# A change to a kernel

A Trainium2 kernel in raw Bass. Each change is traced through the code before it is run; then its result is given, and at the end why.

## The inputs

The reference program's inputs, by name, type and shape:

~~~text
x: float32 [8, 112, 256]
ctx_1024: float32 [8, 375, 256]
mask_BxS2_ff1: float32 [8, 375]
L0_xattn_Wq: float32 [256, 256]
L0_xattn_bq: float32 [256]
L0_xattn_Wk: float32 [256, 256]
L0_xattn_bk: float32 [256]
L0_xattn_Wv: float32 [256, 256]
L0_xattn_bv: float32 [256]
L0_xattn_Wo: float32 [256, 256]
L0_xattn_bo: float32 [256]
L0_ffn_Wg: float32 [256, 8]
L0_ffn_W1: float32 [8, 256, 1024]
L0_ffn_b1: float32 [8, 1024]
L0_ffn_W2: float32 [8, 1024, 256]
L0_ffn_b2: float32 [8, 256]
L1_xattn_Wq: float32 [256, 256]
L1_xattn_bq: float32 [256]
L1_xattn_Wk: float32 [256, 256]
L1_xattn_bk: float32 [256]
L1_xattn_Wv: float32 [256, 256]
L1_xattn_bv: float32 [256]
L1_ffn_W1: float32 [1024, 256]
L1_ffn_b1: float32 [1024]
L1_ffn_W2: float32 [256, 1024]
L1_ffn_b2: float32 [256]
L1_ffn_scale: float32 []
~~~

## The kernel

This version passes the check below. Parts that the changes do not touch are left out, as marked.

~~~python
from contextlib import ExitStack
import numpy as np
import concourse.bass as bass
from concourse import mybir
ALU = mybir.AluOpType
ACT = mybir.ActivationFunctionType
F32 = mybir.dt.float32
BF16 = mybir.dt.bfloat16
I32 = mybir.dt.int32
AX = mybir.AxisListType
P = 128
NB, S, D = 8, 112, 256
S2, KC = 375, 125
NKC = S2 // KC
DT = D // P
H, DK = 16, 16
E, F = 8, 1024
FT = F // P
CAP = NB * S // E
T = NB * S
EPS = 1e-5
HG = 4
UNITS = NKC * (H // HG)
VW = DK + 1
ROWS = 6 * DK
Q_PIECES = (0, 1, 2, 0, 1, 0)
K_PIECES = (0, 1, 0, 1, 0, 2)
RING = 4
PIPE = {
# ... lines 30 to 42 left out
FIRST_K = 3
POOL_K = 2
QW, QCHUNKS, FIRST_Q = 2 * S, NB // 2, 2
Q_UNITS = {7: "QX", 10: "QP", 11: "QS"}
MAX_FROM = 6
POOL_J = 1
GATHER_AHEAD = 3
AT_STEPS = NB + 5
FFN_AT = 8
CTX_FILL = {"C2": 1, "C3": 1, "C4": 4, "C5": 1, "C6": 2}
CTX_BEFORE_EXPERTS = 10
def steps():
    for i in range(-2, NB + 2):
        for u in range(UNITS):
            yield i, u
def max_heads(i, u):
    at = UNITS * i + u - MAX_FROM + 2 * UNITS
    for m in range(at * H // UNITS, (at + 1) * H // UNITS):
        if 0 <= m < NB * H:
            yield divmod(m, H)
def extras(i, u):
    for stage, behind in PIPE[u]:
        first = {"K": FIRST_K, "S": POOL_K, "V": 1}.get(stage[0], 0)
        if first <= i - behind < NB:
            yield stage, i - behind
    if u in Q_UNITS and FIRST_Q <= i + 3 < QCHUNKS:
        yield Q_UNITS[u], i + 3
def combined_in(i):
    return {0: (1, 2), 4: (6, 7)}.get(i, (i + 2,) if i < 4 else ())
# ... lines 72 to 80 left out
MOMENTS, ROWS_DONE = norm_orders()
def build(nc, A):
    out = A["out"]
    with ExitStack() as ctx:
        def sb(name, shape, dt=F32):
            return ctx.enter_context(nc.sbuf_tensor(name, shape, dt))
        def sem(name):
            return ctx.enter_context(nc.semaphore(name))
        k_dram = nc.dram_tensor("k_pieces_dram", (NB, 3, DT * P, S2), BF16).ap()
        q_dram = nc.dram_tensor("q_pieces_dram", (3, DT * P, T), BF16).ap()
        xg_dram = nc.dram_tensor("expert_in_dram", (2 * T, D), F32).ap()
        even_dram = nc.dram_tensor("even_rows_dram", (NB, 2, 4, D), F32).ap()
        eo_dram = nc.dram_tensor("expert_out_dram", (T, D), F32).ap()
        ctxT = sb("ctxT", [P, DT, NB * S2])
        xres = sb("xres", [S, NB, D])
        xn = sb("xn", [S, NB, D])
        xT = sb("xT", [P, DT, T])
        w_in = sb("w_in", [P, 4, DT, D])
# ... lines 99 to 103 left out
        fb1col = sb("fb1col", [P, FT])
# ... lines 105 to 116 left out
        def cut(region, n):
            a = at[0]
            at[0] += n
            assert at[0] <= region.shape[1], (at[0], region.shape)
            return region[:, a:a + n]
# ... lines 122 to 124 left out
        w1f = cut(stackf, DT * F).rearrange("p (k f) -> p k f", k=DT)
        w2f = cut(stackf, FT * D).rearrange("p (f o) -> p f o", f=FT)
# ... lines 127 to 155 left out
        stage = ring[:, 2:4, :].rearrange("p a n -> p (a n)")
# ... lines 157 to 167 left out
        late = ring[:, :, :].rearrange("p a n -> p (a n)")
# ... lines 169 to 174 left out
        maskr = cut(late, NB * S2).rearrange("p (b k) -> p b k", b=NB)
        assert at[0] <= ring.shape[2]
        sc = [cut(late, S2) for _ in range(2)]
        pr = [cut(late, S2) for _ in range(2)]
        pT1 = [cut(late, NKC * S).rearrange("p (c s) -> p c s", c=NKC) for _ in range(2)]
        sm1 = cut(late, 4 * NB).rearrange("p (b j) -> p b j", j=4)
        gT = [cut(late, FT * S).rearrange("p (f s) -> p f s", f=FT) for _ in range(2)]
        at_late = at[0]
        at[0] = 0
        ctx_flat = ctxT[:, :, :].rearrange("p k t -> p (k t)")
        w1b1 = cut(ctx_flat, DT * F).rearrange("p (k f) -> p k f", k=DT)
        w2b1 = cut(ctx_flat, FT * D).rearrange("p (f o) -> p f o", f=FT)
        at[0] = at_late
        def w2_part(w, m, j):
            return w.rearrange("p (r m) (j o) -> p m j r o", m=DT, j=4)[:, m, j]
        w1b = [cut(late, DT * F).rearrange("p (k f) -> p k f", k=DT), w1b1]
        w2b = [w2b0, w2b1]
        even1 = [cut(late, 4 * D).rearrange("p (j d) -> p j d", j=4) for _ in range(2)]
        even2 = [cut(late, 4 * D).rearrange("p (j d) -> p j d", j=4) for _ in range(2)]
        odd = [cut(late, DT * 8).rearrange("p (k j) -> p k j", k=DT) for _ in range(2)]
        outs = [cut(late, D) for _ in range(2)]
        scale_t = sb("scale_t", [P, 1])
        ps = ctx.enter_context(nc.psum_tensor("ps", [P, 8, 512], F32))
        def bank(n):
            return ps[:, n, :]
        filled = [sem(f"bank{n}_filled") for n in range(8)]
        drained = [sem(f"bank{n}_drained") for n in range(8)]
        fills, drains = [0] * 8, [0] * 8
        place = {}
        def filled_at(key):
            n, c, _ = place[key]
            return filled[n], c
        def drained_at(key):
            n, _, c = place[key]
            return drained[n], c
        ld = {n: sem(f"loaded_{n}") for n in
              ("wq", "wk", "wv", "wo", "bias", "wg", "b1", "rows",
               "at1w", "at1rows", "ffnw", "mask", "ffnb1", "scale")}
# ... lines 213 to 247 left out
        mask_ready = sem("mask_terms_ready")
        at_ready = sem("second_scores_ready")
        exp_ready = sem("second_probs_ready")
        xbv_ready = sem("x_plus_bv_ready")
        xb2_ready = sem("x_plus_b2_ready")
        even_written = [sem(f"even_rows_written{n}") for n in range(2)]
        ld_even1 = [sem(f"even_rows_for_w1_loaded{n}") for n in range(2)]
        ld_even2 = [sem(f"even_rows_for_w2_loaded{n}") for n in range(2)]
        w1_ready = sem("w1_of_batch_ready")
        w2_ready = sem("w2_of_batch_ready")
        w2_pool_ready = sem("w2_of_batch_ready_by_gpsimd")
        gelu_ready = sem("gelu_ready")
        stored = [sem(f"out_stored{n}") for n in range(2)]
        dve = sem("dve_step")
        acts = sem("act_step")
# ... lines 263 to 265 left out
        def _(pe):
            def open_bank(key, n, fill=1):
                if drains[n]:
                    pe.wait_ge(drained[n], drains[n])
                fills[n] += fill
                drains[n] += 1
                place[key] = (n, fills[n], drains[n])
                return bank(n)
            def read(key):
                pe.wait_ge(*drained_at(key))
            ring_bank = [0]
            def next_bank(banks):
                ring_bank[0] += 1
                return banks[ring_bank[0] % len(banks)]
            def transpose_x(key, b, n):
                o = open_bank((key, b), n)[:, 0:DT * S].rearrange("p (k s) -> p k s", k=DT)
                for k in range(DT):
                    mm = pe.transpose(o[:, k, :], xn[:, b, k * P:(k + 1) * P], ident[0:S, 0:S])
                mm.then_inc(filled[n], 1)
            def project_k(b, ms, banks):
                pe.wait_ge(ld_ctx[b], 16)
# ... lines 287 to 293 left out
            def turn_x(c, banks):
                pe.wait_ge(xn_ready, 2 * (c + 1))
                for b in (2 * c, 2 * c + 1):
                    transpose_x("XT1", b, next_bank(banks))
# ... lines 298 to 307 left out
            def values(b, c):
                n = next_bank((6, 7))
                o = open_bank(("V", b, c), n)
                for k in range(DT):
                    mm = pe.matmul(o[0:KC, 0:D], ctxT[:, k, b * S2 + c * KC:b * S2 + (c + 1) * KC],
                                   w_in[:, 2, k, :], start=k == 0, stop=k == DT - 1)
                mm.then_inc(filled[n], 1)
# ... lines 315 to 328 left out
            def row_max(b, h):
                n = 2 + h % 2
                o = open_bank(("MX", b, h), n)
                pe.matmul(o[0:S, 0:S2], qstack[0:ROWS, h, b * S:(b + 1) * S], kstack[b % 3][0:ROWS, h, :],
                          start=True, stop=True).then_inc(filled[n], 1)
# ... lines 334 to 451 left out
            def expert_rows(e):
                n = 6 + e % 2
                pe.wait_ge(xe_loaded[e // 4], 16)
                transpose_x("XE", e, n)
# ... lines 456 to 505 left out
            def attend(stage, b):
                s = b % 2
                if stage == 0:
                    pe.wait_ge(xn_ready, ROWS_DONE[3, b])
                    transpose_x("XT3", b, 0)
                elif stage == 1:
                    if b == 0:
                        read("WQK")
                        read("WQKB")
                    read(("XT3", b))
                    o = open_bank(("QK", b), 1)
                    for m in range(DT):
                        for k in range(DT):
                            pe.matmul(o[:, m * S:(m + 1) * S], wqk[:, k, m * P:(m + 1) * P],
                                      xT[:, k, b * S:(b + 1) * S], start=k == 0, stop=k == DT - 1)
                    for k in range(DT):
                        mm = pe.matmul(o[0:S, 2 * S:2 * S + 1], xT[:, k, b * S:(b + 1) * S],
                                       qk_bias[:, DT + k:DT + k + 1], start=k == 0, stop=k == DT - 1)
                    mm.then_inc(filled[1], 1)
                elif stage == 2:
                    read(("QK", b))
                    o = open_bank(("S1", b), 2 + s)
                    for k in range(DT):
                        mm = pe.matmul(o[0:S, 0:S2], qkT[s][:, k, :], ctxT[:, k, b * S2:(b + 1) * S2],
                                       start=k == 0, stop=k == DT - 1)
                    mm.then_inc(filled[2 + s], 1)
                elif stage == 3:
                    pe.wait_ge(exp_ready, b + 1)
                    o = open_bank(("PT", b), 4)
                    for c in range(NKC):
                        mm = pe.transpose(o[0:KC, c * S:(c + 1) * S], pr[s][0:S, c * KC:(c + 1) * KC],
                                          ident[0:S, 0:S])
                    mm.then_inc(filled[4], 1)
                elif stage == 4:
                    read(("PT", b))
                    for c in range(NKC):
                        read(("CV", NKC * b + c))
                    o = open_bank(("O1", b), 6)
                    for c in range(NKC):
                        mm = pe.matmul(o[0:S, 0:D], pT1[s][0:KC, c, :], ctxV[0:KC, NKC * b + c, :],
                                       start=c == 0, stop=c == NKC - 1)
                    mm.then_inc(filled[6], 1)
                elif stage == 5:
                    pe.wait_ge(xn_ready, ROWS_DONE[4, b])
                    transpose_x("XT4", b, 7)
            def ffn(stage, b):
                s = b % 2
                if stage == 1:
                    read(("XT4", b))
                    pe.wait_ge(w1_ready, b + 1)
                    for half in range(2):
                        n = 2 * s + half
                        o = open_bank(("F1", b, half), n)
                        for f in range(4):
                            ft = 4 * half + f
                            for k in range(DT):
                                mm = pe.matmul(o[:, f * S:(f + 1) * S], w1b[s][:, k, ft * P:(ft + 1) * P],
                                               xT[:, k, b * S:(b + 1) * S], start=k == 0, stop=k == DT - 1)
                        mm.then_inc(filled[n], 1)
                elif stage == 2:
                    pe.wait_ge(gelu_ready, FT * (b + 1))
                    pe.wait_ge(w2_ready, b + 1)
                    pe.wait_ge(w2_pool_ready, b + 1)
                    n = 4 + s
                    o = open_bank(("F2", b), n)
                    for ft in range(FT):
                        mm = pe.matmul(o[0:S, 0:D], gT[s][:, ft, :], w2b[s][:, ft, :],
                                       start=ft == 0, stop=ft == FT - 1)
                    mm.then_inc(filled[n], 1)
            for i in range(FFN_AT + NB + 2):
                for stage in (4, 2, 3, 1, 0):
                    if 0 <= i - stage < NB:
                        attend(stage, i - stage)
                for stage in (1, 2):
                    if 0 <= i - FFN_AT - stage < NB:
                        ffn(stage, i - FFN_AT - stage)
                if 0 <= i - 5 < NB:
                    attend(5, i - 5)
        @block.scalar
        def _(act):
            n_act = [0]
            def step(ins):
                n_act[0] += 1
                ins.then_inc(acts, 1)
                act.wait_ge(acts, n_act[0])
            def full(key):
                act.wait_ge(*filled_at(key))
                return bank(place[key][0]), drained[place[key][0]]
            act.dma_start(w_in[:, 1, :, :], A["L0_xattn_Wk"].rearrange("(k p) n -> p k n", p=P)).then_inc(ld["wk"], 16)
            act.dma_start(w_in[:, 0, :, :], A["L0_xattn_Wq"].rearrange("(k p) n -> p k n", p=P)).then_inc(ld["wq"], 16)
            act.dma_start(bcol[:, :, :], A["bias_columns"]).then_inc(ld["bias"], 16)
            act.dma_start(w_in[:, 2, :, :], A["L0_xattn_Wv"].rearrange("(k p) n -> p k n", p=P)).then_inc(ld["wv"], 16)
            act.dma_start(w_in[:, 3, :, :], A["L0_xattn_Wo"].rearrange("(k p) n -> p k n", p=P)).then_inc(ld["wo"], 16)
            act.dma_start(wg[:, :, :], A["L0_ffn_Wg"].rearrange("(k p) n -> p k n", p=P)).then_inc(ld["wg"], 16)
            act.dma_start(browL0[:, :], A["L0_xattn_bo"].partition_broadcast(S)).then_inc(ld["rows"], 16)
            act.dma_start(b1col[:, :, :], A["L0_ffn_b1"]).then_inc(ld["b1"], 16)
            act.dma_start(fb1col[:, :], A["L1_ffn_b1"]).then_inc(ld["ffnb1"], 16)
            def copy_xT(key, b):
                o, free = full((key, b))
                act.activation(xT[:, :, b * S:(b + 1) * S], o[:, 0:DT * S].rearrange("p (k s) -> p k s", k=DT),
                               ACT.Copy).then_inc(free, 1)
            def split_k(b, ms):
                if b >= 2:
# ... lines 609 to 617 left out
                for m in range(DT):
                    act.wait_ge(*drained_at(("K", b, m)))
                act.activation(kp[b % 2][:, 0, :, :], kt[b % 2][:, :, :], ACT.Copy).then_inc(k_high, 1)
            def split_q(c):
# ... lines 622 to 632 left out
            def copy_chunk(c):
                for b in (2 * c, 2 * c + 1):
                    copy_xT("XT1", b)
            def copy_v(b, c):
                if c == 0 and b >= 2:
                    act.wait_ge(pv_units, UNITS * (b - 1))
                o, free = full(("V", b, c))
                act.activation(vones[b % 2][0:KC, c, :, 0:DK],
                               o[0:KC, 0:D].rearrange("p (h w) -> p h w", h=H), ACT.Copy).then_inc(free, 1)
# ... lines 642 to 650 left out
            def exps(b, u):
                w = UNITS * b + u
                o, free = full(("ST", b, u))
                if w >= 3:
                    act.wait_ge(pv_units, w - 2)
                act.activation(pT[w % 3][0:KC, :], o[0:KC, 0:HG * S], ACT.Exp, scale=DK ** -0.5).then_inc(free, 1)
# ... lines 657 to 692 left out
            def copy_context_values(n):
                for _ in range(n):
                    t = chunks_done[0]
                    chunks_done[0] += 1
                    o, free = full(("CV", t))
                    act.activation(ctxV[0:KC, t, :], o[0:KC, 0:D], ACT.Copy).then_inc(free, 1)
# ... lines 699 to 722 left out
            def attend(stage, b):
                s = b % 2
                if stage == 0:
                    copy_xT("XT3", b)
                elif stage == 1:
                    if b == 0:
                        act.wait_ge(*drained_at("WQKB"))
                    if b >= 2:
                        act.wait_ge(*drained_at(("S1", b - 2)))
                    o, free = full(("QK", b))
                    act.activation(tq[s][0:S, :], o[0:S, 2 * S:2 * S + 1], ACT.Identity, bias=bqbk[0:S, :])
                    for m in range(DT):
                        ins = act.activation(qkT[s][:, m, :], o[:, m * S:(m + 1) * S], ACT.Identity,
                                             bias=qk_bias[:, m:m + 1])
                    ins.then_inc(free, 1)
                elif stage == 2:
                    act.wait_ge(at_ready, b + 1)
                    if b >= 2:
                        act.wait_ge(*filled_at(("PT", b - 2)))
                    act.activation(pr[s][0:S, :], sc[s][0:S, :], ACT.Exp, bias=sm1[0:S, b, 1:2],
                                   scale=DK ** -0.5, accum_out=sm1[0:S, b, 2:3]).then_inc(exp_ready, 1)
                elif stage == 3:
                    o, free = full(("PT", b))
                    if b >= 2:
                        act.wait_ge(*filled_at(("O1", b - 2)))
                    act.activation(pT1[s][0:KC, :, :], o[0:KC, 0:NKC * S].rearrange("p (c s) -> p c s", c=NKC),
                                   ACT.Copy).then_inc(free, 1)
                elif stage == 5:
                    copy_xT("XT4", b)
            def gelu(b):
                if b == 0:
                    act.wait_ge(ld["ffnb1"], 16)
                if b >= 2:
                    act.wait_ge(*filled_at(("F2", b - 2)))
                for half in range(2):
                    o, free = full(("F1", b, half))
                    for f in range(4):
                        ft = 4 * half + f
                        act.activation(gT[b % 2][:, ft, :], o[:, f * S:(f + 1) * S], ACT.Gelu,
                                       bias=fb1col[:, ft:ft + 1]).then_inc(gelu_ready, 1)
                    act.wait_ge(gelu_ready, FT * b + 4 * half + 4)
                    act.sem_inc(free, 1)
            o, free = full("WQK")
            act.activation(wqk[:, :, :], o[:, 0:DT * D].rearrange("p (k e) -> p k e", k=DT), ACT.Copy)\
               .then_inc(free, 1)
            o, free = full("WQKB")
            act.activation(qk_bias[:, :], o[:, 0:2 * DT], ACT.Copy)
            act.activation(bqbk[0:S, :], o[0:S, 2 * DT:2 * DT + 1], ACT.Copy).then_inc(free, 1)
            copy_context_values(NB * NKC - chunks_done[0])
            for i in range(FFN_AT + NB + 1):
                for stage in (3, 1, 2, 0):
                    if 0 <= i - stage < NB:
                        attend(stage, i - stage)
                if 0 <= i - FFN_AT - 1 < NB:
                    gelu(i - FFN_AT - 1)
                if 0 <= i - 5 < NB:
                    attend(5, i - 5)
        @block.vector
        def _(v):
            n_dve = [0]
            def step(ins):
                n_dve[0] += 1
                ins.then_inc(dve, 1)
                v.wait_ge(dve, n_dve[0])
            def full(key):
                v.wait_ge(*filled_at(key))
                return bank(place[key][0]), drained[place[key][0]]
            def drained_by_me(key):
                v.wait_ge(*drained_at(key))
            def moments(b):
                step(v.bn_stats(stats[:, b, :], xres[:, b, :]))
                step(v.bn_aggr(mv[:, b, :], stats[:, b, :]))
                v.tensor_scalar(veps[:, b:b + 1], mv[:, b, 1:2], EPS, None, ALU.add).then_inc(var_ready, 1)
            def normalise(norm, b):
                v.wait_ge(rstd_ready, MOMENTS[norm, b])
                v.tensor_scalar(xn[:, b, :], xres[:, b, :], mv[:, b, 0:1], rstd[:, b:b + 1],
                                ALU.subtract, ALU.mult).then_inc(xn_ready, 1)
            def split_k(b):
                v.wait_ge(k_high, b + 1)
                step(v.tensor_tensor(kr[:, :, :], kt[b % 2][:, :, :], kp[b % 2][:, 0, :, :], ALU.subtract))
                step(v.tensor_copy(kp[b % 2][:, 1, :, :], kr[:, :, :]))
                v.tensor_tensor(kp[b % 2][:, 2, :, :], kr[:, :, :], kp[b % 2][:, 1, :, :], ALU.subtract)\
                 .then_inc(k_split, 1)
                v.wait_ge(k_split, b + 1)
# ... lines 807 to 835 left out
            def row_max(b, h):
                o, free = full(("MX", b, h))
                v.tensor_reduce(mneg[:, b % 2, h:h + 1], o[0:S, 0:S2], AX.X, ALU.max, negate=True).then_inc(free, 1)
# ... lines 839 to 913 left out
            def finish(e):
                o, free = full(("DN", e))
                v.wait_ge(ld_b2[e % 2], 16 * (e // 2 + 1))
                if e >= 2:
                    v.wait_ge(eo_stored[e % 2], 16 * (e // 2))
                v.tensor_tensor(eo[e % 2][:, :], o[0:S, 0:D], b2row[e % 2][:, :], ALU.add).then_inc(free, 1)
            for e in range(E):
# ... lines 921 to 923 left out
                for f in range(4):
                    ins = v.tensor_scalar(hid[e % 2][:, 4 + f, :], o[:, f * S:(f + 1) * S],
                                          b1col[:, e, 4 + f:5 + f], 0.0, ALU.add, ALU.max)
                ins.then_inc(free, 1)
                if e:
                    finish(e - 1)
            finish(E - 1)
            def combine(b):
                v.wait_ge(got_rows[b], 16)
                step(v.scalar_tensor_tensor(xres[:, b, :], xn[:, b, :], gate[:, b:b + 1], xres[:, b, :],
                                            ALU.mult, ALU.add))
                moments(b)
            def attend(stage, b):
                s = b % 2
                if stage == 2:
                    o, free = full(("S1", b))
                    v.wait_ge(mask_ready, b + 1)
                    if b >= 2:
                        v.wait_ge(exp_ready, b - 1)
                    v.scalar_tensor_tensor(sc[s][0:S, :], o[0:S, 0:S2], tq[s][0:S, :], maskr[0:S, b, :],
                                           ALU.add, ALU.add).then_inc(free, 1)
                    drained_by_me(("S1", b))
                    step(v.tensor_reduce(sm1[0:S, b, 0:1], sc[s][0:S, :], AX.X, ALU.max, negate=True))
                    v.tensor_scalar(sm1[0:S, b, 1:2], sm1[0:S, b, 0:1], DK ** -0.5, None, ALU.mult)\
                     .then_inc(at_ready, 1)
                elif stage == 4:
                    v.wait_ge(exp_ready, b + 1)
                    step(v.reciprocal(sm1[0:S, b, 3:4], sm1[0:S, b, 2:3]))
                    o, free = full(("O1", b))
                    v.wait_ge(xbv_ready, b + 1)
                    v.scalar_tensor_tensor(xres[:, b, :], o[0:S, 0:D], sm1[0:S, b, 3:4], xres[:, b, :],
                                           ALU.mult, ALU.add).then_inc(free, 1)
                    drained_by_me(("O1", b))
                    moments(b)
            def add_rank_one(which, b):
                s = b % 2
                if which == 1:
                    if b == 0:
                        v.wait_ge(ld["scale"], 16)
                        v.wait_ge(ld["ffnw"], 32)
                    if b >= 2:
                        v.wait_ge(w2_ready, b - 1)
                        v.wait_ge(w2_pool_ready, b - 1)
                        for half in range(2):
                            v.wait_ge(*filled_at(("F1", b - 2, half)))
                    drained_by_me(("XT4", b))
                    step(v.tensor_scalar(odd[s][:, :, :], xT[:, :, b * S + 2:b * S + 18:2], scale_t[:, :], None,
                                         ALU.mult))
                    v.wait_ge(ld_even1[s], 16 * (b // 2 + 1))
                    for k in range(DT):
                        for j in range(4):
                            ins = v.scalar_tensor_tensor(w1b[s][:, k, j * D:(j + 1) * D], even1[s][:, j, :],
                                                         odd[s][:, k, j:j + 1], w1f[:, k, j * D:(j + 1) * D],
                                                         ALU.mult, ALU.add)
                    ins.then_inc(w1_ready, 1)
                else:
                    if b >= 2:
                        v.wait_ge(*filled_at(("F2", b - 2)))
                    v.wait_ge(ld_even2[s], 16 * (b // 2 + 1))
                    for m in range(DT):
                        for j in range(4 - POOL_J):
                            ins = v.scalar_tensor_tensor(w2_part(w2b[s], m, j),
                                                         even2[s][:, j, :].rearrange("p (o r) -> p r o", r=4),
                                                         odd[s][:, m, 4 + j:5 + j], w2_part(w2f, m, j),
                                                         ALU.mult, ALU.add)
                    ins.then_inc(w2_ready, 1)
            def finish_ffn(b):
                o, free = full(("F2", b))
                v.wait_ge(xb2_ready, b + 1)
                if b >= 2:
                    v.wait_ge(stored[b % 2], 16 * (b // 2))
                v.tensor_tensor(outs[b % 2][0:S, :], o[0:S, 0:D], xres[:, b, :], ALU.add).then_inc(free, 1)
            combine(0)
            for i in range(FFN_AT + NB + 2):
                if 0 <= i - 5 < NB:
                    normalise(4, i - 5)
                if i < NB:
                    normalise(3, i)
                for b in combined_in(i):
                    combine(b)
                for stage in (4, 2):
                    if 0 <= i - stage < NB:
                        attend(stage, i - stage)
                j = i - FFN_AT
                if 0 <= j < NB:
                    add_rank_one(1, j)
                if 0 <= j - 1 < NB:
                    add_rank_one(2, j - 1)
                if 0 <= j - 2 < NB:
                    finish_ffn(j - 2)
        @block.gpsimd
        def _(g):
            n_pool = [0]
            def step(ins):
                n_pool[0] += 1
                ins.then_inc(pools, 1)
                g.wait_ge(pools, n_pool[0])
            def root(norm, b):
                g.wait_ge(var_ready, MOMENTS[norm, b])
                g.tensor_tensor(rstd[:, b:b + 1], veps[:, b:b + 1], neghalf[:, b:b + 1], ALU.pow)\
                 .then_inc(rstd_ready, 1)
            def diagonal(ap, base, pattern, cm):
                step(g.affine_select(out=ap, in_=ap, compare_op=ALU.not_equal, fill=1.0, base=base,
                                     pattern=pattern, channel_multiplier=cm))
# ... lines 1028 to 1052 left out
            for i, u in steps():
                for stage, b in extras(i, u):
# ... lines 1055 to 1065 left out
                    elif stage == "D6":
# ... lines 1067 to 1069 left out
                        g.indirect_dma_start(out=xg_dram, out_offset=bass.IndirectOffsetOnAxis(
                            ap=idx_put[:, b:b + 1], axis=0), in_=xn[:, b, :], in_offset=None).then_inc(put, 16)
            g.wait_ge(ld["mask"], 16)
            for b in range(NB):
# ... lines 1074 to 1077 left out
            def plus(b, r, s):
                g.tensor_tensor(xres[:, b, :], xres[:, b, :], browL1[:, r, :], ALU.add).then_inc(s, 1)
            for i in range(NB + GATHER_AHEAD):
                if i < NB:
# ... lines 1082 to 1087 left out
                    g.wait_ge(ld["at1rows"], 32)
                if GATHER_AHEAD + 2 <= i < GATHER_AHEAD + 7:
                    g.wait_ge(xn_ready, ROWS_DONE[3, i - GATHER_AHEAD - 2])
                    plus(i - GATHER_AHEAD - 2, 0, xbv_ready)
            def add_rank_one(b):
                s = b % 2
                g.wait_ge(w1_ready, b + 1)
                if b >= 2:
                    g.wait_ge(*filled_at(("F2", b - 2)))
                g.wait_ge(ld_even2[s], 16 * (b // 2 + 1))
                parts = [(m, j) for m in range(DT) for j in range(4 - POOL_J, 4)]
                for m, j in parts:
                    ins = g.tensor_scalar(w2_part(w2b[s], m, j), even2[s][:, j, :].rearrange("p (o r) -> p r o", r=4),
                                          odd[s][:, m, 4 + j:5 + j], None, ALU.mult)
                step(ins)
                for m, j in parts:
                    ins = g.tensor_tensor(w2_part(w2b[s], m, j), w2_part(w2b[s], m, j), w2_part(w2f, m, j), ALU.add)
                ins.then_inc(w2_pool_ready, 1)
            for i in range(FFN_AT + NB + 1):
                if 5 <= i < NB:
                    g.wait_ge(xn_ready, ROWS_DONE[3, i])
                    plus(i, 0, xbv_ready)
                if 0 <= i - 4 < NB:
                    root(4, i - 4)
                if 0 <= i - 5 < NB:
                    g.wait_ge(xn_ready, ROWS_DONE[4, i - 5])
                    plus(i - 5, 1, xb2_ready)
                if 0 <= i - FFN_AT - 1 < NB:
                    add_rank_one(i - FFN_AT - 1)
        @block.sync
        def _(sp):
            def wait_filled(key):
                sp.wait_ge(*filled_at(key))
            def kp_of(name, **kw):
                return A[name].rearrange("(k p) n -> p k n", p=P)
            def load_ctx(b):
                sp.dma_start(ctxT[:, :, b * S2:(b + 1) * S2],
                             A["ctxT"].rearrange("(k p) t -> p k t", p=P)[:, :, b * S2:(b + 1) * S2])\
                  .then_inc(ld_ctx[b], 16)
# ... lines 1127 to 1134 left out
            def load_b2(e):
                sp.dma_start(b2row[e % 2][:, :], A["L0_ffn_b2"][e].partition_broadcast(S)).then_inc(ld_b2[e % 2], 16)
            for n, (b0, b1) in enumerate(((0, 2), (2, NB))):
                sp.dma_start(xres[:, b0:b1, :], A["x"].rearrange("b s d -> s b d")[:, b0:b1, :]).then_inc(ld_x[n], 16)
# ... lines 1139 to 1142 left out
            def write_k(b):
                sp.wait_ge(k_split, b + 1)
                sp.dma_start(k_dram[b].rearrange("c (m p) k -> p c m k", p=P), kp[b % 2][:, :, :, :])\
                  .then_inc(k_written[b % 2], 16)
            def write_q(c):
                sp.wait_ge(q_split, c + 1)
                sp.dma_start(q_dram.rearrange("c (m p) t -> p c m t", p=P)[:, :, :, c * QW:(c + 1) * QW],
                             qp[c % 2][:, :, :, :]).then_inc(q_written[c % 2], 16)
# ... lines 1151 to 1157 left out
            def stack_q(c):
                sp.wait_ge(q_written[c % 2], 16 * (c // 2 + 1))
                for j, piece in enumerate(Q_PIECES):
                    sp.dma_start(qstack[j * DK:(j + 1) * DK, :, c * QW:(c + 1) * QW],
                                 q_dram[piece].rearrange("(h d) t -> d h t", d=DK)[:, :, c * QW:(c + 1) * QW])\
                      .then_inc(ld_qstack[c], 16)
# ... lines 1164 to 1214 left out
            for half in range(2):
                sp.dma_start(xn[:, 4 * half:4 * half + 4, :],
                             xg_dram[0:T].rearrange("(e c) d -> c e d", e=E)[:, 4 * half:4 * half + 4, :])\
                  .then_inc(xe_loaded[half], 16)
            sp.dma_start(w1f, A["L1_ffn_W1"].rearrange("(k p) f -> p k f", p=P)).then_inc(ld["ffnw"], 16)
            sp.dma_start(w2f, A["L1_ffn_W2"].rearrange("(f p) o -> p f o", p=P)).then_inc(ld["ffnw"], 16)
            for e in range(E):
                wait_filled(("DN", e))
                if e + RING < E:
                    load_expert(e + RING)
                if e == E - RING:
                    sp.dma_start(maskr[0:S, :, :].rearrange("p b k -> p (b k)"),
                                 A["mask"].partition_broadcast(S)).then_inc(ld["mask"], 16)
                sp.wait_ge(*drained_at(("DN", e)))
                if e + 2 < E:
                    load_b2(e + 2)
                sp.dma_start(eo_dram[e * CAP:(e + 1) * CAP, :], eo[e % 2][:, :]).then_inc(eo_stored[e % 2], 16)
            def spread_even_rows(b):
                s = b % 2
                sp.wait_ge(xn_ready, ROWS_DONE[4, b])
                sp.dma_start(even_dram[b].rearrange("w j d -> (w j) d"), xn[1:17:2, b, :]).then_inc(even_written[s], 16)
                sp.wait_ge(even_written[s], 16 * (b // 2 + 1))
                if b >= 2:
                    sp.wait_ge(w1_ready, b - 1)
                sp.dma_start(even1[s].rearrange("p j d -> p (j d)"),
                             even_dram[b, 0].rearrange("j d -> (j d)").partition_broadcast(P)).then_inc(ld_even1[s], 16)
                if b >= 2:
                    sp.wait_ge(w2_ready, b - 1)
                    sp.wait_ge(w2_pool_ready, b - 1)
                sp.dma_start(even2[s].rearrange("p j d -> p (j d)"),
                             even_dram[b, 1].rearrange("j d -> (j d)").partition_broadcast(P)).then_inc(ld_even2[s], 16)
            for b in range(NB + 4):
                if b < NB:
                    spread_even_rows(b)
                if b >= 4:
                    sp.wait_ge(*drained_at(("F2", b - 4)))
                    sp.dma_start(out[b - 4], outs[b % 2][0:S, :]).then_inc(stored[b % 2], 16)
            for n in range(2):
                sp.wait_ge(stored[n], 16 * NB // 2)
BIAS_COLUMNS = ("L0_xattn_bq", "L0_xattn_bk", "L1_xattn_bq", "L1_xattn_bk", "L0_xattn_bv")
_INS = {
    "x": lambda v: v["x"],
    "ctxT": lambda v: v["ctx_1024"].reshape(NB * S2, D).T,
# ... lines 1258 to 1279 left out
def kernel(**inputs):
# ... lines 1281 to 1287 left out
    for name, lay in _INS.items():
        a = _np.ascontiguousarray(lay(given))
        arrays[f"in_{name}"] = a
        aps[name] = nc.dram_tensor(f"in_{name}", a.shape, _mybir.dt.from_np(a.dtype), kind="ExternalInput").ap()
    aps["out"] = nc.dram_tensor("out_dram", (NB, S, D), _mybir.dt.float32, kind="ExternalOutput").ap()
# ... lines 1293 to 1296 left out
~~~

## The check

Each version is built for the chip and then run in the instruction-level simulator with its race detector on. The run must end, and the outputs must be finite and agree with the reference within bounds. A version can fail by a data race, a semaphore race, a deadlock, NaN or inf, wrong values, a read of memory that it has not written, or a refusal by the build. The simulator fills memory that was never written with NaN and refuses most reads of bytes that still belong to an earlier tile.

## Change 1, to the kernel above

~~~diff
--- before.py
+++ after.py
@@ -48,7 +48,15 @@
 POOL_J = 1
 GATHER_AHEAD = 3
 AT_STEPS = NB + 5
-FFN_AT = 8
+FFN_AT = 9
+NPAIR = NB // 2
+def first_of(i):
+    j = i - FFN_AT
+    if j == 0:
+        return 0
+    return (j + 1) // 2 if j > 0 and j % 2 and (j + 1) // 2 < NPAIR else None
+def second_of(i):
+    return i - FFN_AT - 1 if 0 <= i - FFN_AT - 1 < NB else None
 CTX_FILL = {"C2": 1, "C3": 1, "C4": 4, "C5": 1, "C6": 2}
 CTX_BEFORE_EXPERTS = 10
 def steps():
@@ -89,7 +97,8 @@
         k_dram = nc.dram_tensor("k_pieces_dram", (NB, 3, DT * P, S2), BF16).ap()
         q_dram = nc.dram_tensor("q_pieces_dram", (3, DT * P, T), BF16).ap()
         xg_dram = nc.dram_tensor("expert_in_dram", (2 * T, D), F32).ap()
-        even_dram = nc.dram_tensor("even_rows_dram", (NB, 2, 4, D), F32).ap()
+        even_dram = nc.dram_tensor("even_rows_dram", (NB, 4, D), F32).ap()
+        u_dram = nc.dram_tensor("x_by_odd_rows_dram", (NPAIR, 4, 2 * S), F32).ap()
         eo_dram = nc.dram_tensor("expert_out_dram", (T, D), F32).ap()
         ctxT = sb("ctxT", [P, DT, NB * S2])
         xres = sb("xres", [S, NB, D])
@@ -178,20 +187,19 @@
         pr = [cut(late, S2) for _ in range(2)]
         pT1 = [cut(late, NKC * S).rearrange("p (c s) -> p c s", c=NKC) for _ in range(2)]
         sm1 = cut(late, 4 * NB).rearrange("p (b j) -> p b j", j=4)
-        gT = [cut(late, FT * S).rearrange("p (f s) -> p f s", f=FT) for _ in range(2)]
+        gT = [cut(late, FT * 2 * S).rearrange("p (f s) -> p f s", f=FT) for _ in range(2)]
         at_late = at[0]
         at[0] = 0
         ctx_flat = ctxT[:, :, :].rearrange("p k t -> p (k t)")
-        w1b1 = cut(ctx_flat, DT * F).rearrange("p (k f) -> p k f", k=DT)
         w2b1 = cut(ctx_flat, FT * D).rearrange("p (f o) -> p f o", f=FT)
         at[0] = at_late
         def w2_part(w, m, j):
             return w.rearrange("p (r m) (j o) -> p m j r o", m=DT, j=4)[:, m, j]
-        w1b = [cut(late, DT * F).rearrange("p (k f) -> p k f", k=DT), w1b1]
         w2b = [w2b0, w2b1]
-        even1 = [cut(late, 4 * D).rearrange("p (j d) -> p j d", j=4) for _ in range(2)]
+        uT = [cut(late, 2 * S) for _ in range(2)]
+        ubc = [cut(late, 4 * 2 * S).rearrange("p (j s) -> p j s", j=4) for _ in range(2)]
         even2 = [cut(late, 4 * D).rearrange("p (j d) -> p j d", j=4) for _ in range(2)]
-        odd = [cut(late, DT * 8).rearrange("p (k j) -> p k j", k=DT) for _ in range(2)]
+        odd = [cut(late, DT * 4).rearrange("p (k j) -> p k j", k=DT) for _ in range(2)]
         outs = [cut(late, D) for _ in range(2)]
         scale_t = sb("scale_t", [P, 1])
         ps = ctx.enter_context(nc.psum_tensor("ps", [P, 8, 512], F32))
@@ -251,9 +259,12 @@
         xbv_ready = sem("x_plus_bv_ready")
         xb2_ready = sem("x_plus_b2_ready")
         even_written = [sem(f"even_rows_written{n}") for n in range(2)]
-        ld_even1 = [sem(f"even_rows_for_w1_loaded{n}") for n in range(2)]
+        u_ready = sem("x_by_odd_rows_ready")
+        u_written = [sem(f"x_by_odd_rows_written{n}") for n in range(2)]
+        ld_u = [sem(f"x_by_odd_rows_loaded{n}") for n in range(2)]
+        odd_ready = sem("odd_rows_ready")
         ld_even2 = [sem(f"even_rows_for_w2_loaded{n}") for n in range(2)]
-        w1_ready = sem("w1_of_batch_ready")
+        pre_ready = sem("first_layer_sums_ready")
         w2_ready = sem("w2_of_batch_ready")
         w2_pool_ready = sem("w2_of_batch_ready_by_gpsimd")
         gelu_ready = sem("gelu_ready")
@@ -548,39 +559,52 @@
                 elif stage == 5:
                     pe.wait_ge(xn_ready, ROWS_DONE[4, b])
                     transpose_x("XT4", b, 7)
-            def ffn(stage, b):
-                s = b % 2
-                if stage == 1:
+            def by_odd_rows(p):
+                for b in (2 * p, 2 * p + 1):
                     read(("XT4", b))
-                    pe.wait_ge(w1_ready, b + 1)
-                    for half in range(2):
-                        n = 2 * s + half
-                        o = open_bank(("F1", b, half), n)
-                        for f in range(4):
-                            ft = 4 * half + f
-                            for k in range(DT):
-                                mm = pe.matmul(o[:, f * S:(f + 1) * S], w1b[s][:, k, ft * P:(ft + 1) * P],
-                                               xT[:, k, b * S:(b + 1) * S], start=k == 0, stop=k == DT - 1)
-                        mm.then_inc(filled[n], 1)
-                elif stage == 2:
-                    pe.wait_ge(gelu_ready, FT * (b + 1))
-                    pe.wait_ge(w2_ready, b + 1)
-                    pe.wait_ge(w2_pool_ready, b + 1)
-                    n = 4 + s
-                    o = open_bank(("F2", b), n)
-                    for ft in range(FT):
-                        mm = pe.matmul(o[0:S, 0:D], gT[s][:, ft, :], w2b[s][:, ft, :],
-                                       start=ft == 0, stop=ft == FT - 1)
+                n = 5
+                o = open_bank(("U", p), n)
+                for x, b in enumerate((2 * p, 2 * p + 1)):
+                    for k in range(DT):
+                        mm = pe.matmul(o[0:4, x * S:(x + 1) * S], xT[:, k, b * S + 2:b * S + 10:2],
+                                       xT[:, k, b * S:(b + 1) * S], start=k == 0, stop=k == DT - 1)
+                mm.then_inc(filled[n], 1)
+            def first_layer(p):
+                if p == 0:
+                    pe.wait_ge(ld["ffnw"], 32)
+                for b in (2 * p, 2 * p + 1):
+                    read(("XT4", b))
+                for n in range(4):
+                    o = open_bank(("F1", p, n), n)
+                    for f in range(2):
+                        ft = 2 * n + f
+                        for k in range(DT):
+                            mm = pe.matmul(o[:, f * 2 * S:(f + 1) * 2 * S], w1f[:, k, ft * P:(ft + 1) * P],
+                                           xT[:, k, 2 * p * S:2 * (p + 1) * S], start=k == 0, stop=k == DT - 1)
                     mm.then_inc(filled[n], 1)
-            for i in range(FFN_AT + NB + 2):
+            def second_layer(b):
+                p, x = divmod(b, 2)
+                pe.wait_ge(gelu_ready, FT * (p + 1))
+                pe.wait_ge(w2_ready, b + 1)
+                pe.wait_ge(w2_pool_ready, b + 1)
+                n = 4 + x
+                o = open_bank(("F2", b), n)
+                for ft in range(FT):
+                    mm = pe.matmul(o[0:S, 0:D], gT[p % 2][:, ft, x * S:(x + 1) * S], w2b[x][:, ft, :],
+                                   start=ft == 0, stop=ft == FT - 1)
+                mm.then_inc(filled[n], 1)
+            for i in range(FFN_AT + NB + 1):
                 for stage in (4, 2, 3, 1, 0):
                     if 0 <= i - stage < NB:
                         attend(stage, i - stage)
-                for stage in (1, 2):
-                    if 0 <= i - FFN_AT - stage < NB:
-                        ffn(stage, i - FFN_AT - stage)
+                if first_of(i) is not None:
+                    first_layer(first_of(i))
+                if second_of(i) is not None:
+                    second_layer(second_of(i))
                 if 0 <= i - 5 < NB:
                     attend(5, i - 5)
+                if 0 <= i - 7 < NB and i % 2:
+                    by_odd_rows((i - 7) // 2)
         @block.scalar
         def _(act):
             n_act = [0]
@@ -749,19 +773,21 @@
                                    ACT.Copy).then_inc(free, 1)
                 elif stage == 5:
                     copy_xT("XT4", b)
-            def gelu(b):
-                if b == 0:
+            def place_u(p):
+                if p == 0:
+                    act.wait_ge(ld["scale"], 16)
+                if p >= 2:
+                    act.wait_ge(u_written[p % 2], 16 * (p // 2))
+                o, free = full(("U", p))
+                act.activation(uT[p % 2][0:4, :], o[0:4, 0:2 * S], ACT.Copy, scale=scale_t[0:4, :]).then_inc(free, 1)
+            def gelu(p):
+                if p == 0:
                     act.wait_ge(ld["ffnb1"], 16)
-                if b >= 2:
-                    act.wait_ge(*filled_at(("F2", b - 2)))
-                for half in range(2):
-                    o, free = full(("F1", b, half))
-                    for f in range(4):
-                        ft = 4 * half + f
-                        act.activation(gT[b % 2][:, ft, :], o[:, f * S:(f + 1) * S], ACT.Gelu,
-                                       bias=fb1col[:, ft:ft + 1]).then_inc(gelu_ready, 1)
-                    act.wait_ge(gelu_ready, FT * b + 4 * half + 4)
-                    act.sem_inc(free, 1)
+                for ft in range(FT):
+                    if ft % 2 == 0:
+                        act.wait_ge(pre_ready, 4 * p + ft // 2 + 1)
+                    act.activation(gT[p % 2][:, ft, :], gT[p % 2][:, ft, :], ACT.Gelu, bias=fb1col[:, ft:ft + 1])\
+                       .then_inc(gelu_ready, 1)
             o, free = full("WQK")
             act.activation(wqk[:, :, :], o[:, 0:DT * D].rearrange("p (k e) -> p k e", k=DT), ACT.Copy)\
                .then_inc(free, 1)
@@ -773,10 +799,12 @@
                 for stage in (3, 1, 2, 0):
                     if 0 <= i - stage < NB:
                         attend(stage, i - stage)
-                if 0 <= i - FFN_AT - 1 < NB:
-                    gelu(i - FFN_AT - 1)
                 if 0 <= i - 5 < NB:
                     attend(5, i - 5)
+                if 0 <= i - 7 < NB and i % 2:
+                    place_u((i - 7) // 2)
+                if first_of(i) is not None:
+                    gelu(first_of(i))
         @block.vector
         def _(v):
             n_dve = [0]
@@ -955,38 +983,41 @@
                                            ALU.mult, ALU.add).then_inc(free, 1)
                     drained_by_me(("O1", b))
                     moments(b)
-            def add_rank_one(which, b):
+            def add_rank_one_to_sums(p):
+                s = p % 2
+                if p >= 2:
+                    v.wait_ge(*filled_at(("F2", 2 * p - 3)))
+                v.wait_ge(ld_u[s], 16 * (p // 2 + 1))
+                for n in range(4):
+                    o, free = full(("F1", p, n))
+                    for f in range(2):
+                        for x in range(2):
+                            even = (2 * p + x) * S + 1 + 2 * n
+                            ins = v.scalar_tensor_tensor(gT[s][:, 2 * n + f, x * S:(x + 1) * S],
+                                                         ubc[s][:, n, x * S:(x + 1) * S], xT[:, f, even:even + 1],
+                                                         o[:, (2 * f + x) * S:(2 * f + x + 1) * S], ALU.mult, ALU.add)
+                    ins.then_inc(free, 1)
+                    drained_by_me(("F1", p, n))
+                    v.sem_inc(pre_ready, 1)
+            def second_weights(b):
                 s = b % 2
-                if which == 1:
-                    if b == 0:
-                        v.wait_ge(ld["scale"], 16)
-                        v.wait_ge(ld["ffnw"], 32)
-                    if b >= 2:
-                        v.wait_ge(w2_ready, b - 1)
-                        v.wait_ge(w2_pool_ready, b - 1)
-                        for half in range(2):
-                            v.wait_ge(*filled_at(("F1", b - 2, half)))
-                    drained_by_me(("XT4", b))
-                    step(v.tensor_scalar(odd[s][:, :, :], xT[:, :, b * S + 2:b * S + 18:2], scale_t[:, :], None,
-                                         ALU.mult))
-                    v.wait_ge(ld_even1[s], 16 * (b // 2 + 1))
-                    for k in range(DT):
-                        for j in range(4):
-                            ins = v.scalar_tensor_tensor(w1b[s][:, k, j * D:(j + 1) * D], even1[s][:, j, :],
-                                                         odd[s][:, k, j:j + 1], w1f[:, k, j * D:(j + 1) * D],
-                                                         ALU.mult, ALU.add)
-                    ins.then_inc(w1_ready, 1)
-                else:
-                    if b >= 2:
-                        v.wait_ge(*filled_at(("F2", b - 2)))
-                    v.wait_ge(ld_even2[s], 16 * (b // 2 + 1))
-                    for m in range(DT):
-                        for j in range(4 - POOL_J):
-                            ins = v.scalar_tensor_tensor(w2_part(w2b[s], m, j),
-                                                         even2[s][:, j, :].rearrange("p (o r) -> p r o", r=4),
-                                                         odd[s][:, m, 4 + j:5 + j], w2_part(w2f, m, j),
-                                                         ALU.mult, ALU.add)
-                    ins.then_inc(w2_ready, 1)
+                if b == 0:
+                    v.wait_ge(ld["scale"], 16)
+                    v.wait_ge(ld["ffnw"], 32)
+                if b >= 2:
+                    v.wait_ge(w2_pool_ready, b - 1)
+                drained_by_me(("XT4", b))
+                step(v.tensor_scalar(odd[s][:, :, :], xT[:, :, b * S + 10:b * S + 18:2], scale_t[:, :], None, ALU.mult))
+                v.sem_inc(odd_ready, 1)
+                if b >= 2:
+                    v.wait_ge(*filled_at(("F2", b - 2)))
+                v.wait_ge(ld_even2[s], 16 * (b // 2 + 1))
+                for m in range(DT):
+                    for j in range(4 - POOL_J):
+                        ins = v.scalar_tensor_tensor(w2_part(w2b[s], m, j),
+                                                     even2[s][:, j, :].rearrange("p (o r) -> p r o", r=4),
+                                                     odd[s][:, m, j:j + 1], w2_part(w2f, m, j), ALU.mult, ALU.add)
+                ins.then_inc(w2_ready, 1)
             def finish_ffn(b):
                 o, free = full(("F2", b))
                 v.wait_ge(xb2_ready, b + 1)
@@ -994,7 +1025,7 @@
                     v.wait_ge(stored[b % 2], 16 * (b // 2))
                 v.tensor_tensor(outs[b % 2][0:S, :], o[0:S, 0:D], xres[:, b, :], ALU.add).then_inc(free, 1)
             combine(0)
-            for i in range(FFN_AT + NB + 2):
+            for i in range(FFN_AT + NB + 1):
                 if 0 <= i - 5 < NB:
                     normalise(4, i - 5)
                 if i < NB:
@@ -1004,13 +1035,12 @@
                 for stage in (4, 2):
                     if 0 <= i - stage < NB:
                         attend(stage, i - stage)
-                j = i - FFN_AT
-                if 0 <= j < NB:
-                    add_rank_one(1, j)
-                if 0 <= j - 1 < NB:
-                    add_rank_one(2, j - 1)
-                if 0 <= j - 2 < NB:
-                    finish_ffn(j - 2)
+                if first_of(i) is not None:
+                    add_rank_one_to_sums(first_of(i))
+                if 0 <= i - FFN_AT < NB:
+                    second_weights(i - FFN_AT)
+                if second_of(i) is not None:
+                    finish_ffn(second_of(i))
         @block.gpsimd
         def _(g):
             n_pool = [0]
@@ -1091,14 +1121,14 @@
                     plus(i - GATHER_AHEAD - 2, 0, xbv_ready)
             def add_rank_one(b):
                 s = b % 2
-                g.wait_ge(w1_ready, b + 1)
+                g.wait_ge(odd_ready, b + 1)
                 if b >= 2:
                     g.wait_ge(*filled_at(("F2", b - 2)))
                 g.wait_ge(ld_even2[s], 16 * (b // 2 + 1))
                 parts = [(m, j) for m in range(DT) for j in range(4 - POOL_J, 4)]
                 for m, j in parts:
                     ins = g.tensor_scalar(w2_part(w2b[s], m, j), even2[s][:, j, :].rearrange("p (o r) -> p r o", r=4),
-                                          odd[s][:, m, 4 + j:5 + j], None, ALU.mult)
+                                          odd[s][:, m, j:j + 1], None, ALU.mult)
                 step(ins)
                 for m, j in parts:
                     ins = g.tensor_tensor(w2_part(w2b[s], m, j), w2_part(w2b[s], m, j), w2_part(w2f, m, j), ALU.add)
@@ -1112,8 +1142,8 @@
                 if 0 <= i - 5 < NB:
                     g.wait_ge(xn_ready, ROWS_DONE[4, i - 5])
                     plus(i - 5, 1, xb2_ready)
-                if 0 <= i - FFN_AT - 1 < NB:
-                    add_rank_one(i - FFN_AT - 1)
+                if 0 <= i - FFN_AT < NB:
+                    add_rank_one(i - FFN_AT)
         @block.sync
         def _(sp):
             def wait_filled(key):
@@ -1232,23 +1262,33 @@
             def spread_even_rows(b):
                 s = b % 2
                 sp.wait_ge(xn_ready, ROWS_DONE[4, b])
-                sp.dma_start(even_dram[b].rearrange("w j d -> (w j) d"), xn[1:17:2, b, :]).then_inc(even_written[s], 16)
+                sp.dma_start(even_dram[b], xn[9:17:2, b, :]).then_inc(even_written[s], 16)
                 sp.wait_ge(even_written[s], 16 * (b // 2 + 1))
-                if b >= 2:
-                    sp.wait_ge(w1_ready, b - 1)
-                sp.dma_start(even1[s].rearrange("p j d -> p (j d)"),
-                             even_dram[b, 0].rearrange("j d -> (j d)").partition_broadcast(P)).then_inc(ld_even1[s], 16)
                 if b >= 2:
                     sp.wait_ge(w2_ready, b - 1)
                     sp.wait_ge(w2_pool_ready, b - 1)
                 sp.dma_start(even2[s].rearrange("p j d -> p (j d)"),
-                             even_dram[b, 1].rearrange("j d -> (j d)").partition_broadcast(P)).then_inc(ld_even2[s], 16)
-            for b in range(NB + 4):
-                if b < NB:
-                    spread_even_rows(b)
-                if b >= 4:
-                    sp.wait_ge(*drained_at(("F2", b - 4)))
-                    sp.dma_start(out[b - 4], outs[b % 2][0:S, :]).then_inc(stored[b % 2], 16)
+                             even_dram[b].rearrange("j d -> (j d)").partition_broadcast(P)).then_inc(ld_even2[s], 16)
+            def spread_u(p):
+                s = p % 2
+                sp.wait_ge(*drained_at(("U", p)))
+                sp.dma_start(u_dram[p], uT[s][0:4, :]).then_inc(u_written[s], 16)
+                sp.wait_ge(u_written[s], 16 * (p // 2 + 1))
+                if p >= 2:
+                    sp.wait_ge(pre_ready, 4 * (p - 1))
+                sp.dma_start(ubc[s].rearrange("p j s -> p (j s)"),
+                             u_dram[p].rearrange("j s -> (j s)").partition_broadcast(P)).then_inc(ld_u[s], 16)
+            def store(b):
+                sp.wait_ge(*drained_at(("F2", b)))
+                sp.dma_start(out[b], outs[b % 2][0:S, :]).then_inc(stored[b % 2], 16)
+            spread_even_rows(0)
+            spread_even_rows(1)
+            for b in range(NB):
+                if b % 2 == 0:
+                    spread_u(b // 2)
+                if b + 2 < NB:
+                    spread_even_rows(b + 2)
+                store(b)
             for n in range(2):
                 sp.wait_ge(stored[n], 16 * NB // 2)
 BIAS_COLUMNS = ("L0_xattn_bq", "L0_xattn_bk", "L1_xattn_bq", "L1_xattn_bk", "L0_xattn_bv")
~~~

### Trace

1. The diff, hunk by hunk.
- Constants: `FFN_AT` goes 8 to 9; `NPAIR`=4, `first_of`, `second_of` are added.
- DRAM: `even_dram` becomes (NB,4,D); `u_dram` (4,4,224) is new.
- `late`/`ctx_flat` cuts: `gT` doubles; `w1b`, `w1b1`, `even1` go; `uT`, `ubc` come; `odd` shrinks; `w2b1` moves to the front of `ctx_flat`.
- Semaphores: `ld_even1`, `w1_ready` go; `u_ready`, `u_written`, `ld_u`, `odd_ready`, `pre_ready` come.
- PE: `by_odd_rows` (bank 5), `first_layer` (banks 0-3), `second_layer` (banks 4, 5).
- ACT: `place_u`, and `gelu` in place on `gT`.
- DVE: `add_rank_one_to_sums`, `second_weights`; the loop is one trip shorter.
- Pool: `add_rank_one` waits on `odd_ready`, one trip earlier.
- SP: `spread_even_rows`, `spread_u`, `store`, and a new order of calls.

2. Schedules by hand. `first_of(i)`: i=9 gives j=0, so pair 0. i=10 gives j=1, (1+1)//2=1 < 4, so pair 1. i=11 gives None, i=12 gives 2, i=14 gives 3, and i=16 gives 4, which is refused. `second_of(i)` is i-10 for i=10..17, so batches 0..7. The loops run i=0..17, so every pair and batch is served once.

3. Does `late` still fit? Per partition in fp32: `gT` +1792, `w1b` -2048, `even1` -2048, `uT` +448, `ubc` +1792, `odd` from 32 to 16, so -16. The net is -80 elements, or -320 bytes. `ctx_flat` loses one cut. There is no new pressure on space.

4. PSUM widths. F1 uses `f * 2 * S` for f<2, so 448 fp32 columns; U uses 224; both fit a 512-column bank. The Trainium skill's PSUM page says a `first_mm` matmul clears the bits of the whole bank on its quadrants. Within F1 each f finishes its k loop before the next f starts, and the same holds for x in U. No unfinished sum loses its bits.

5. Does the algebra hold? The old first layer added `even1[j,d] * odd[k,j]` to column j*D+d of W1. The new sums take u_j = sum of x times row 2+2j, scaled by `scale_t`, multiply by row 1+2j at `xT[:, f, even]`, and put the result in ft=2j+f. Since d=f*P+p, `even = (2*p + x) * S + 1 + 2 * n` names the same element. For W2 the old columns `4 + j` read rows 10+2j, now `b * S + 10`; the even rows for W2 were 9,11,13,15, now `xn[9:17:2]`. All match.

6. Does `w2b1` now overwrite context still being read? It covers `ctx_flat` 0..2047, which is k=0 for batches 0 to 5. Its first DVE writer, `second_weights(1)`, sits at i=10, after DVE `attend(2, 7)` at i=9 waited for S1(7) to be filled. PE matmuls complete in program order, so the score reads of `ctxT` are over. Pool's writer waits `odd_ready` 2, which follows the same point. The lines of `project_context` are left out.

7. Bank 5 is shared by U and odd F2. On PE the order is U(0) at i=7, U(1) at 9, F2(1) then U(2) at 11, F2(3) then U(3) at 13. `open_bank` waits for every earlier drain, so although ACT drains U and DVE drains F2, each count has only one possible next increment. `drained_at(("U", p))` is therefore a safe count.

8. Pair 0, engine by engine.
- PE i=7: `by_odd_rows(0)` reads XT4(0) and XT4(1), opened at i=5 and i=6.
- ACT i=7: `copy_xT("XT4", 2)`, then `place_u(0)`, which fills `uT[0]` and drains bank 5.
- SP: `spread_even_rows(0)`, `(1)`, then `spread_u(0)` waits for that drain, writes `u_dram[0]`, waits `u_written[0]` 16, and loads `ubc[0]`, raising `ld_u[0]` to 16.
- PE i=9: `first_layer(0)` opens banks 0-3. Bank 3 held S1(7), drained by DVE in `attend(2, 7)` at i=9, before the sums.
- DVE i=9: `add_rank_one_to_sums(0)` waits `ld_u[0]` 16 and F1(0), then raises `pre_ready` to 4. `second_weights(0)` follows and needs `ld_even2[0]` 16, loaded early by SP.
Pair 0 can finish its sums and `second_weights(0)`.

9. Pair 1 at i=10. DVE's order in that trip is `normalise(4, 5)`, `attend(4, 6)`, `add_rank_one_to_sums(1)`, `second_weights(1)`, `finish_ffn(0)`. The sums have s=1 and p=1, so the wait is `v.wait_ge(ld_u[1], 16 * (0 + 1))`, that is 16. Who raises `ld_u[1]`? Only `spread_u` with odd p, so `spread_u(1)` first.

10. When does SP reach `spread_u(1)`? The loop is
- b=0: `spread_u(0)`, `spread_even_rows(2)`, `store(0)`;
- b=1: `spread_even_rows(3)`, `store(1)`;
- b=2: `spread_u(1)`, and so on.
`store(0)` begins with `sp.wait_ge(*drained_at(("F2", 0)))`. That drain is the `.then_inc(free, 1)` in `finish_ffn(0)`, and no other instruction supplies it: bank 4's next fill waits for it.

11. Does `finish_ffn(0)` lie before the sums of pair 1 on DVE? `second_of(10)` is 0, so it is in trip i=10, and in that trip the call order puts `add_rank_one_to_sums(first_of(i))` first. So DVE waits for `ld_u[1]`, SP waits in `store(0)` for F2(0)'s drain, and that drain stands behind DVE's wait. The cycle has two instructions.

12. Could another engine open it? PE may run `second_layer(0)` only after `first_layer(1)` at i=10; even if it fills F2(0), the drain belongs to DVE. ACT's `place_u(1)` at i=9 drains U(1), but SP is not there to read `uT[1]`. Pool touches neither semaphore. No DMA already issued raises `ld_u[1]`. The wait is on a static value, so timing does not matter.

13. Remaining places. `gelu` in place waits `pre_ready`, and `gT` is rewritten for p=2 only after F2(1). `uT` reuse waits `u_written`, and `ubc` reuse waits `pre_ready` 4*(p-1). `odd` reuse has `w2_pool_ready` b-1, plus DVE's own earlier `filled_at(("F2", ...))` wait in `finish_ffn`. `u_ready` is never used. In `place_u`, a per-partition scale on an ACTIVATE reading PSUM is a form the Trainium skill's ScalarE page describes. No earlier fault shows in the printed lines.

14. Weighing. Space, banks and values close. The one fault is the order on SP: the second pair's `ubc` load stands behind the stores of batches 0 and 1, while DVE wants it before finishing batch 0. It holds on every schedule, before any output is stored. The forecast is a hang at DVE trip i=10, with `ld_u[1]` still 0.

Verdict before the run: it deadlocks (chance of passing: 3 in 100).

### Result

The version deadlocked.

~~~text
DeadlockException: Deadlock detected!
simulate(): machine quiescent with 14 timeline(s) still parked — deadlock:
  Core 0: DVE waits for SP, SP waits for DVE.
  Core 0: DVE is stuck at I-4672 (EventSemaphore, just before kernel.py:996): x_by_odd_rows_loaded1 (Sem204) is 0 and must be >= 16. SP I-5433 (DMACopy, kernel.py:1279) would add 16, but comes 6 instructions after I-5421, where SP is stuck; 1 more instruction would add to it.
  Core 0: SP is stuck at I-5421 (DMAC
~~~

## Trying a fix

Steps 9 to 11 found it: DVE waits for `ld_u[1]` (Sem204, 0, needs 16), while SP stands at I-5421, likely `store(0)`; its text is cut. I-5433 comes six instructions later. Each `spread_u(p)`, p >= 1, must precede `store(2 * p - 2)`, since the same order recurs at pairs 2 and 3.

~~~diff
--- before.py
+++ after.py
@@ -1284,7 +1284,8 @@
             spread_even_rows(0)
             spread_even_rows(1)
+            spread_u(0)
             for b in range(NB):
-                if b % 2 == 0:
-                    spread_u(b // 2)
+                if b % 2 == 0 and b // 2 + 1 < NPAIR:
+                    spread_u(b // 2 + 1)
                 if b + 2 < NB:
                     spread_even_rows(b + 2)
~~~

Pairs 1, 2 and 3 now load before `store(0)`, `store(2)` and `store(4)`. The new risk is waiting too early: U(2) and U(3) need bank 5 drained by `finish_ffn(1)` and `finish_ffn(3)`. The first needs no store, and the second needs only `store(1)`, already issued, so no new cycle appears. The buffer waits on `pre_ready` stay. A race or wrong value hidden by the early hang remains the larger doubt. Chance of passing: 85 in 100.

The patched version passed the check.

The run confirms that this order of SP's calls lets every wait be met in the simulator; the patched version was not run on a chip. It cures the fault and keeps the whole change, giving up only that `spread_even_rows(b + 2)` and `store(b)` stand behind the next pair's `spread_u`. In the forecast, "needs only `store(1)`" is too narrow: `finish_ffn(2)`, ahead of `finish_ffn(3)` on DVE, also waits for `store(0)`.

## Why change 1 failed

The rule comes from the code: each engine meets its waits in program order, so a load must not stand behind any wait, a store's or another load's, that the consumer satisfies only after using that load. `store(0)` was the first such wait. `spread_even_rows(3)`, also ahead of `spread_u(1)`, was a second: it waits for `w2_ready` 2, which DVE raises in `second_weights(1)`, after the sums of pair 1. The patch puts `spread_u(1)` before both. Before the change SP stored `out[b - 4]`, four batches behind its row spreading. A chip would hang too (not run): the debugging page of the Trainium skill lists unsatisfiable semaphore waits as a cause of hangs.

The trace in hindsight. The forecast before the first run was right; steps 9 to 11 decided it.

Step 1 has two false phrases. "the loop is one trip shorter": DVE ran 8+8+2=18 trips and now runs 9+8+1=18. Pool's `add_rank_one` "one trip earlier": batch b ran at i=8+1+b and now runs at i=9+b, the same trip.

Step 14 calls the load's place behind the stores the one fault, and so misses the wait in `spread_even_rows(3)`; moving the stores alone behind `spread_u(1)` would have left a deadlock. Step 6 rests partly on the unprinted `project_context`. The patched version's pass, with only SP's order of calls changed, supports what the trace said of space, banks and values in the simulator.

To carry over. When one engine issues both the loads and the stores of a consumer, list both engines' calls trip by trip and check that each load precedes every store or other load that waits for something the consumer does only after using the first load.
